# A change to a kernel

A Trainium2 kernel in raw Bass for eight cores. Each change is traced through the code before it is run; then its result is given, and at the end why.

## The inputs

From the reference program:

~~~python
kernel_name = 'mk_seq_postln_d1_jaxref_1024_aa1f2e'
def setup_inputs(seed: int = 0):
    np.random.seed(seed)
    _w = jnp.asarray
    def _L0_attn_setup():
        import jax, jax.numpy as jnp
        import numpy as np
        B, T, D = (8, 2048, 1024)
        K_SIZE = 1024
        key = jax.random.key(seed)
        ks = jax.random.split(key, 4)
        s = 0.02
        return {'minibatch': jax.random.normal(ks[0], (B, T, D), dtype=jnp.float32), 'Wq': jax.random.normal(ks[1], (D, K_SIZE), dtype=jnp.float32) * s, 'bq': jnp.zeros((K_SIZE,), dtype=jnp.float32), 'Wk': jax.random.normal(ks[2], (D, K_SIZE), dtype=jnp.float32) * s, 'bk': jnp.zeros((K_SIZE,), dtype=jnp.float32), 'Wv': jax.random.normal(ks[3], (D, D), dtype=jnp.float32) * s, 'bv': jnp.zeros((D,), dtype=jnp.float32)}
    _L0_attn_in = _L0_attn_setup()
    def _L0_ffn_setup():
        import jax, jax.numpy as jnp
        import numpy as np
        D_MODEL = 1024
        M = 64
        INNER = 16
        key = jax.random.key(seed)
        ks = jax.random.split(key, 9)
        def init(k, shape, fan_in):
            bound = 1.0 / np.sqrt(fan_in)
            return jax.random.uniform(k, shape, jnp.float32, -bound, bound)
        x = jax.random.normal(ks[0], (16, 4096, D_MODEL), dtype=jnp.float32)
        Win = init(ks[1], (D_MODEL, M), D_MODEL)
        bin_ = init(ks[2], (M,), D_MODEL)
        W1 = init(ks[3], (M, INNER), 1)
        b1 = init(ks[4], (M, INNER), 1)
        W2 = init(ks[5], (M, INNER), INNER)
        b2 = init(ks[6], (M,), INNER)
        Wout = init(ks[7], (M, D_MODEL), M)
        bout = init(ks[8], (D_MODEL,), M)
        return {'x': x, 'Win': Win, 'bin_': bin_, 'W1': W1, 'b1': b1, 'W2': W2, 'b2': b2, 'Wout': Wout, 'bout': bout}
    _L0_ffn_in = _L0_ffn_setup()
    _d = {
        "L0_attn_minibatch": _L0_attn_in["minibatch"],
        "L0_attn_Wq": _L0_attn_in["Wq"],
        "L0_attn_bq": _L0_attn_in["bq"],
        "L0_attn_Wk": _L0_attn_in["Wk"],
        "L0_attn_bk": _L0_attn_in["bk"],
        "L0_attn_Wv": _L0_attn_in["Wv"],
        "L0_attn_bv": _L0_attn_in["bv"],
        "L0_ffn_Win": _L0_ffn_in["Win"],
        "L0_ffn_bin_": _L0_ffn_in["bin_"],
        "L0_ffn_W1": _L0_ffn_in["W1"],
        "L0_ffn_b1": _L0_ffn_in["b1"],
        "L0_ffn_W2": _L0_ffn_in["W2"],
        "L0_ffn_b2": _L0_ffn_in["b2"],
        "L0_ffn_Wout": _L0_ffn_in["Wout"],
        "L0_ffn_bout": _L0_ffn_in["bout"],
    }
    _x0 = _d["L0_attn_minibatch"]
    _d["L0_attn_minibatch"] = jax.random.normal(jax.random.fold_in(jax.random.key(seed), 1), (8, 2048, 1024), dtype=_x0.dtype)
    del _x0
    return _d
~~~

## The kernel

This version passes the check below.

~~~python
import numpy as np
import concourse.bass as bass
import concourse.mybir as mybir
from concourse.bass_utils import run_bass_kernel_spmd
from contextlib import ExitStack
F32 = mybir.dt.float32
BF16 = mybir.dt.bfloat16
AF = mybir.ActivationFunctionType
ALU = mybir.AluOpType
AX = mybir.AxisListType
T, D = 2048, 1024
NT, NDC = 16, 8
M, INNER = 64, 16
NXS = 8
VS = D + M
CW = [T - 128 * jc for jc in range(NT)]
COFF = [sum(CW[:jc]) for jc in range(NT)]
PTOT = sum(CW)
NCH = [2 if w > 1024 else 1 for w in CW]
CH0 = [sum(NCH[:jc]) for jc in range(NT)]
LATE = 12
NRA = 5
BANK6, BANK7 = 6 * 512, 7 * 512
def chunk(jc, c):
    return COFF[jc] + 1024 * c, min(1024, CW[jc] - 1024 * c)
def big_slots():
    slot, n = {}, 0
    for s in range(LATE):
        for c in range(NCH[s]):
            slot["s", s, c] = n % 3
            n += 1
        slot["k", 4 + s] = n % 3
        n += 1
        if s >= 1:
            slot["r", s - 1] = n % 3
            n += 1
        if s >= 3:
            slot["o", s - 3] = n % 3
            n += 1
    slot["o", 9] = 2
    for s in range(LATE, NT + 1):
        if s < NT:
            slot["s", s, 0] = 2
        slot["r", s - 1] = s % 2
        slot["o", s - 2] = 2
    slot["o", 15] = 1
    return slot
SLOT = big_slots()
BASE = [0, 1024, 2048]
def build_nc(debug=False):
    nc = bass.Bass("TRN2", target_bir_lowering=False)
    def din(name, shape):
        return nc.dram_tensor(name, shape, F32, kind="ExternalInput").ap()
    x_h = din("x", [T, D])
    xt_h = din("xt", [D, T])
    wqT_h = din("wqT", [D, D])
    wkT_h = din("wkT", [D, D])
    wv_h = din("wv", [D, D])
    wvT_h = din("wvT", [D, D])
    bq_h = din("bqT", [128, 8])
    bk_h = din("bkT", [128, 8])
    bv_h = din("bvT", [128, 8])
    bvb_h = din("bvb", [128, D])
    win_h = din("win", [D, M])
    bin_h = din("bin2", [128, 1])
    w1c_h = din("w1c", [128, 8])
    b1c_h = din("b1c", [128, 8])
    w2d_h = din("w2d", [128, 8 * M])
    b2c_h = din("b2c", [M, 1])
    wout_h = din("wout", [M, D])
    boutr_h = din("boutr", [1, D])
    mask_h = din("mask", [128, 128])
    ident_h = din("ident", [128, 128])
    z_h = nc.dram_tensor("z", [T, D], F32, kind="ExternalOutput").ap()
    left, right, sems = ExitStack(), ExitStack(), ExitStack()
    def sbl(name, shape, dtype):
        return left.enter_context(nc.sbuf_tensor(name + "_sb", shape, dtype, side="left"))
    def sem(name):
        return sems.enter_context(nc.semaphore(name))
    ps = left.enter_context(nc.psum_tensor("ps", [128, 4096], F32))
    xT = sbl("xT", [128, NDC * T], BF16)
    Kp = sbl("Kp", [128, NDC * T], BF16)
    V = sbl("V", [128, NT * VS], BF16)
    P = sbl("P", [128, PTOT], BF16)
    B = sbl("B", [128, NDC * D], BF16)
    bvb = sbl("bvb", [128, D], BF16)
    mask = sbl("mask", [128, 128], BF16)
    ident = sbl("ident", [128, 128], BF16)
    onesm = sbl("onesm", [128, 128], BF16)
    winc = sbl("winc", [128, NDC * M], BF16)
    winc2 = sbl("winc2", [128, NDC * M], BF16)
    WU = sbl("WU", [128, NDC * 65], BF16)
    w2d = sbl("w2d", [128, 8 * M], BF16)
    wout = sbl("wout", [M + 1, D], BF16)
    w1c = sbl("w1c", [128, 8], F32)
    b1c = sbl("b1c", [128, 8], F32)
    b1x = sbl("b1x", [128, 8], F32)
    bin2 = sbl("bin2", [128, 1], F32)
    b2c = sbl("b2c", [M, 1], F32)
    b2x = sbl("b2x", [M, 1], F32)
    nb1 = sbl("nb1", [128, 8], F32)
    b1h = sbl("b1h", [128, 8], BF16)
    bq = sbl("bq", [128, 8], BF16)
    bk = sbl("bk", [128, 8], BF16)
    bv = sbl("bv", [128, 8], BF16)
    bvw = sbl("bvw", [128, M], F32)
    w_s = sbl("w_s", [128, 8], F32)
    qk_s = sbl("qk_s", [128, 1], F32)
    c_s = sbl("c_s", [128, 16], F32)
    eps = sbl("eps", [128, 1], F32)
    nm0 = sbl("nm0", [128, 16], F32)
    nm1 = sbl("nm1", [128, 16], F32)
    nmr = sbl("nmr", [128, 16], F32)
    eb = sbl("eb", [128, 32], F32)
    S_s = sbl("S_s", [128, 32], F32)
    f0 = sbl("f0", [128, 16], F32)
    St = sbl("St", [128, 16], F32)
    R1 = sbl("R1", [128, 16], F32)
    R0 = sbl("R0", [128, 16], F32)
    ysum = sbl("ysum", [128, 32], F32)
    nmean = sbl("nmean", [128, 32], F32)
    ssq = sbl("ssq", [128, 32], F32)
    lnv = sbl("lnv", [128, 32], F32)
    rstd = sbl("rstd", [128, 32], F32)
    sb2 = sbl("sb2", [128, 2 * 128], BF16)
    gTs = sbl("gTs", [M + 1, 2 * 128], BF16)
    r1 = ExitStack()
    wv = r1.enter_context(nc.sbuf_tensor("wv_sb", [128, NDC * D], BF16, side="right"))
    wkT = r1.enter_context(nc.sbuf_tensor("wkT_sb", [128, NDC * D], BF16, side="right"))
    wqT = r1.enter_context(nc.sbuf_tensor("wqT_sb", [128, NDC * D], BF16, side="right"))
    wvf = Kp[:, :].bitcast(F32)
    x0f = P[:, 0:8192].bitcast(F32)
    wvT = P[:, 8192:16384]
    bvrep = P[:, 16384:17408]
    bkrep = Kp[:, 0:D]
    winf = B[:, 0:2 * NDC * M].bitcast(F32)
    sWv = [sem(f"sWv{k}") for k in range(8)]
    sX0 = [sem(f"sX0_{k}") for k in range(8)]
    sX1 = [sem(f"sX1_{k}") for k in range(4)]
    sX2, sX3, sWk, sWq, sBv, sWvT = sem("sX2"), sem("sX3"), sem("sWk"), sem("sWq"), sem("sBv"), sem("sWvT")
    sCst, sFfn, sFb, sWin, sZst = sem("sCst"), sem("sFfn"), sem("sFb"), sem("sWin"), sem("sZst")
    sXs = [sem(f"sXs{k}") for k in range(NXS)]
    pV, pCs, pB, pW, pU, pK, pVw = (sem("pV"), sem("pCs"), sem("pB"), sem("pW"), sem("pU"),
                                    sem("pK"), sem("pVw"))
    pS, pSp, pR, pT, pG, pO = sem("pS"), sem("pSp"), sem("pR"), sem("pT"), sem("pG"), sem("pO")
    vX0, vV, vRep, vWc, vWu, vU, vVw, vSet, vOne = (
        sem("vX0"), sem("vV"), sem("vRep"), sem("vWc"), sem("vWu"), sem("vU"), sem("vVw"),
        sem("vSet"), sem("vOne"))
    vB1, vH, pB2 = sem("vB1"), sem("vH"), sem("pB2")
    vMax, vMin, vEb, vSum, vRc, vR0, vSc = (sem("vMax"), sem("vMin"), sem("vEb"), sem("vSum"),
                                            sem("vRc"), sem("vR0"), sem("vSc"))
    vY, vNm, vS, vG, vZp, vNm2, vZ = (sem("vY"), sem("vNm"), sem("vS"), sem("vG"), sem("vZp"),
                                      sem("vNm2"), sem("vZ"))
    aWv, aB, aK, aEx, aF0, aSq, aLn, aRs, aH, aSq2, aLn2, aRs2 = (
        sem("aWv"), sem("aB"), sem("aK"), sem("aEx"), sem("aF0"), sem("aSq"), sem("aLn"),
        sem("aRs"), sem("aH"), sem("aSq2"), sem("aLn2"), sem("aRs2"))
    emptied = {}
    def pair(k):
        return ps[:, k * 1024:(k + 1) * 1024]
    csum = ps[:, BANK6:BANK6 + 64]
    bvwp = ps[:, BANK6 + 64:BANK6 + 128]
    wp, up, qkp = BANK6 + 128, BANK6 + 136, BANK6 + 144
    VWP = (2 * 1024, 2 * 1024 + 512, BANK6 + 256)
    VWT = ((0, 7), (7, 7), (14, 2))
    with nc.Block() as block:
        xT3 = xT[:, :].rearrange("p (c t) -> p c t", c=NDC)
        xt3 = xt_h.rearrange("(c p) t -> p c t", p=128)
        V3 = V[:, :].rearrange("p (t v) -> p t v", t=NT)
        WU3 = WU[:, :].rearrange("p (c m) -> p c m", c=NDC)
        @block.gpsimd
        def _(g):
            g.wait_ge(sX0[5], 16)
            g.dma_start(out=bvb[:, :], in_=bvb_h).then_inc(sBv, 16)
            for k in range(4):
                g.dma_start(out=xT3[:, 2 * k:2 * k + 2, 512:1024],
                            in_=xt3[:, 2 * k:2 * k + 2, 512:1024]).then_inc(sX1[k], 16)
            g.dma_start(out=xT3[:, :, 1024:1536], in_=xt3[:, :, 1024:1536]).then_inc(sX2, 16)
            g.dma_start(out=xT3[:, :, 1536:2048], in_=xt3[:, :, 1536:2048]).then_inc(sX3, 16)
            g.dma_start(out=bq[:, :], in_=bq_h).then_inc(sCst, 16)
            g.dma_start(out=bk[:, :], in_=bk_h).then_inc(sCst, 16)
            g.dma_start(out=bv[:, :], in_=bv_h).then_inc(sCst, 16)
            g.dma_start(out=wkT[:, :].rearrange("p (c o) -> p c o", c=NDC),
                        in_=wkT_h.rearrange("(c p) o -> p c o", p=128)).then_inc(sWk, 16)
            g.dma_start(out=wqT[:, :].rearrange("p (c o) -> p c o", c=NDC),
                        in_=wqT_h.rearrange("(c p) o -> p c o", p=128)).then_inc(sWq, 16)
            g.dma_start(out=wvT.rearrange("p (c o) -> p c o", c=NDC),
                        in_=wvT_h.rearrange("(c p) o -> p c o", p=128)).then_inc(sWvT, 16)
            g.dma_start(out=mask[:, :], in_=mask_h).then_inc(sFfn, 16)
            g.dma_start(out=ident[:, :], in_=ident_h).then_inc(sFfn, 16)
            g.dma_start(out=w2d[:, :], in_=w2d_h).then_inc(sFfn, 16)
            g.dma_start(out=wout[0:M, :], in_=wout_h).then_inc(sFfn, 16)
            g.dma_start(out=wout[M:M + 1, :], in_=boutr_h).then_inc(sFfn, 16)
        @block.tensor
        def _(t):
            def vmm(tt, vt, kc, k):
                return t.matmul(ps[:, k * 1024 + vt * 512:k * 1024 + vt * 512 + 512],
                                xT[:, kc * T + tt * 128:kc * T + tt * 128 + 128],
                                wv[:, kc * D + vt * 512:kc * D + vt * 512 + 512],
                                start=(kc == 0), stop=(kc == 7))
            for kc in range(6):
                t.wait_ge(vX0, kc + 1)
                t.wait_ge(aWv, kc + 1)
                for tt in range(4):
                    for vt in range(2):
                        vmm(tt, vt, kc, tt)
            t.wait_ge(vX0, 8)
            t.wait_ge(aWv, 8)
            for tt in range(4):
                for vt in range(2):
                    for kc in (6, 7):
                        ins = vmm(tt, vt, kc, tt)
                ins.then_inc(pV, 1)
            for h in range(2):
                for kc in range(NDC):
                    if h == 0 and kc % 2 == 0:
                        t.wait_ge(sX1[kc // 2], 16)
                    for tt in (4 + 2 * h, 5 + 2 * h):
                        if kc == 0:
                            t.wait_ge(vV, tt - 4 + 1)
                        for vt in range(2):
                            ins = vmm(tt, vt, kc, tt - 4)
                        if kc == 7:
                            ins.then_inc(pV, 1)
            for tt in range(8, 16):
                if tt == 8:
                    t.wait_ge(sX2, 16)
                if tt == 12:
                    t.wait_ge(sX3, 16)
                k = (tt - 8) % 3
                t.wait_ge(vV, 4 + k + 1 if tt < 11 else tt - 3 + 1)
                for vt in range(2):
                    for kc in range(NDC):
                        ins = vmm(tt, vt, kc, k)
                ins.then_inc(pV, 1)
                if tt == 9:
                    t.wait_ge(vV, 8)
                    t.wait_ge(vOne, 2)
                    t.wait_ge(sWin, 16)
                    for kc in range(NDC):
                        ins = t.matmul(csum, onesm[:, :], winc2[:, kc * M:(kc + 1) * M],
                                       start=(kc == 0), stop=(kc == 7))
                    ins.then_inc(pCs, 1)
            t.wait_ge(sWk, 16)
            t.wait_ge(sWq, 16)
            t.wait_ge(sCst, 48)
            t.wait_ge(vWc, 1)
            for dc in range(NDC):
                k = (8 + dc) % 3
                if dc < 3:
                    t.wait_ge(vV, 14 + dc)
                else:
                    t.wait_ge(aB, dc - 2)
                for h in range(2):
                    for kc in range(NDC):
                        o = k * 1024 + h * 512
                        ins = t.matmul(ps[:, o:o + 512],
                                       wkT[:, kc * D + dc * 128:kc * D + dc * 128 + 128],
                                       wqT[:, kc * D + h * 512:kc * D + h * 512 + 512],
                                       start=(kc == 0), stop=(kc == 7))
                ins.then_inc(pB, 1)
                for kc in range(NDC):
                    t.matmul(ps[:, wp + dc:wp + dc + 1],
                             wqT[:, kc * D + dc * 128:kc * D + dc * 128 + 128],
                             bk[:, kc:kc + 1], start=(kc == 0), stop=(kc == 7))
                for kc in range(NDC):
                    t.matmul(ps[:, up + dc:up + dc + 1],
                             wkT[:, kc * D + dc * 128:kc * D + dc * 128 + 128],
                             bq[:, kc:kc + 1], start=(kc == 0), stop=(kc == 7))
            t.wait_ge(vRep, 2)
            for kc in range(NDC):
                t.matmul(ps[:, qkp:qkp + 1], bkrep[:, kc * 128:(kc + 1) * 128],
                         bq[:, kc:kc + 1], start=(kc == 0), stop=(kc == 7))
            t.wait_ge(vWc, 2)
            for kc in range(NDC):
                ins = t.matmul(bvwp, bvrep[:, kc * 128:(kc + 1) * 128],
                               winc[:, kc * M:(kc + 1) * M], start=(kc == 0), stop=(kc == 7))
            ins.then_inc(pW, 1)
            t.wait_ge(sWvT, 16)
            for dc in range(NDC):
                for kc in range(NDC):
                    ins = t.matmul(ps[:, BANK7 + dc * M:BANK7 + (dc + 1) * M],
                                   wvT[:, kc * D + dc * 128:kc * D + dc * 128 + 128],
                                   winc[:, kc * M:(kc + 1) * M], start=(kc == 0), stop=(kc == 7))
            ins.then_inc(pU, 1)
            for u in range(4):
                k = (1, 2, 0, 1)[u]
                if u == 0:
                    t.wait_ge(aB, 8)
                if u == 3:
                    t.wait_ge(aK, 2)
                for h in range(2):
                    oc = 2 * u + h
                    for kc in range(NDC):
                        ins = t.matmul(ps[:, k * 1024 + h * 512:k * 1024 + h * 512 + 512],
                                       B[:, kc * D + oc * 128:kc * D + oc * 128 + 128],
                                       xT[:, kc * T:kc * T + 512],
                                       start=(kc == 0), stop=(kc == 7))
                ins.then_inc(pK, 1)
            t.wait_ge(vU, 2)
            t.wait_ge(aK, 4)
            t.wait_ge(vWu, 4)
            for n in range(3):
                t0, nt = VWT[n]
                for tt in range(t0, t0 + nt):
                    o = VWP[n] + (tt - t0) * 65
                    for kc in range(NDC):
                        ins = t.matmul(ps[:, o:o + 65],
                                       xT[:, kc * T + tt * 128:kc * T + tt * 128 + 128],
                                       WU[:, kc * 65:kc * 65 + 65],
                                       start=(kc == 0), stop=(kc == 7))
                ins.then_inc(pVw, 1)
        emptied[0] = (aK, 6)
        emptied[1] = (aK, 8)
        emptied[2] = (vVw, 4)
        @block.vector
        def _(v):
            v.memset(onesm[:, :], -1.0 / D).then_inc(vOne, 1)
            v.memset(eps[:, :], 1e-5).then_inc(vSet, 1)
            v.memset(gTs[M:M + 1, :], 1.0).then_inc(vSet, 1)
            for kc in range(NDC):
                v.wait_ge(sX0[kc], 16)
                v.tensor_copy(xT3[:, kc, 0:512], x0f[:, kc * 512:(kc + 1) * 512]).then_inc(vX0, 1)
            v.wait_ge(sBv, 16)
            def vevac(tt, k):
                v.wait_ge(pV, tt + 1)
                v.tensor_tensor(V3[:, tt, 0:D], pair(k), bvb[:, :], ALU.add).then_inc(vV, 1)
            for tt in range(4):
                vevac(tt, tt)
            v.wait_ge(sWin, 16)
            v.tensor_copy(winc2[:, :], winf).then_inc(vOne, 1)
            for tt in range(4, 8):
                vevac(tt, tt - 4)
            for tt in range(8, 16):
                vevac(tt, (tt - 8) % 3)
                if tt == 10:
                    v.wait_ge(pCs, 1)
                    v.tensor_tensor(winc[:, :].rearrange("p (c m) -> p c m", c=NDC),
                                    winf.rearrange("p (c m) -> p c m", c=NDC),
                                    csum.unsqueeze(1).to_broadcast([128, NDC, M]),
                                    ALU.add).then_inc(vWc, 1)
                    v.wait_ge(vWc, 1)
                    v.tensor_scalar(winc2[:, :], winc[:, :], 2.0, None, ALU.mult).then_inc(vWc, 1)
            v.wait_ge(sFb, 64)
            v.scalar_tensor_tensor(b1x[:, :], w1c[:, :], bin2[:, 0:1], b1c[:, :],
                                   ALU.mult, ALU.add).then_inc(vB1, 1)
            v.wait_ge(vB1, 1)
            v.tensor_scalar(nb1[:, :], b1x[:, :], -1.0, None, ALU.mult).then_inc(vB1, 1)
            v.tensor_copy(b1h[:, :], b1x[:, :]).then_inc(vB1, 1)
            v.wait_ge(sCst, 48)
            v.tensor_copy(bkrep.rearrange("p (c m) -> p c m", c=NDC),
                          bk[:, :].unsqueeze(2).to_broadcast([128, NDC, 128])).then_inc(vRep, 1)
            v.tensor_copy(bvrep.rearrange("p (c m) -> p c m", c=NDC),
                          bv[:, :].unsqueeze(2).to_broadcast([128, NDC, 128])).then_inc(vRep, 1)
            v.wait_ge(pW, 1)
            v.tensor_copy(w_s[:, :], ps[:, wp:wp + 8]).then_inc(vWu, 1)
            v.tensor_copy(WU3[:, :, 64:65], ps[:, up:up + 8].unsqueeze(2)).then_inc(vWu, 1)
            v.tensor_copy(qk_s[:, :], ps[:, qkp:qkp + 1]).then_inc(vWu, 1)
            v.tensor_copy(bvw[:, :], bvwp).then_inc(vWu, 1)
            v.wait_ge(pU, 1)
            v.tensor_copy(WU3[:, :, 0:M],
                          ps[:, BANK7:BANK7 + 512].rearrange("p (c m) -> p c m", c=NDC)
                          ).then_inc(vU, 2)
            v.wait_ge(vWu, 4)
            for n in range(3):
                t0, nt = VWT[n]
                src = ps[:, VWP[n]:VWP[n] + nt * 65].rearrange("p (t m) -> p t m", t=nt)
                v.wait_ge(pVw, n + 1)
                v.tensor_scalar(c_s[:, t0:t0 + nt].unsqueeze(2), src[:, :, 64:65], qk_s[:, 0:1],
                                None, ALU.add).then_inc(vVw, 1)
                v.tensor_tensor(V3[:, t0:t0 + nt, D:VS], src[:, :, 0:M],
                                bvw[:, :].unsqueeze(1).to_broadcast([128, nt, M]),
                                ALU.add).then_inc(vVw, 1)
        def k_evac(a, n, k):
            nt, u = n // 4, n % 4
            a.wait_ge(pK, n + 1)
            for h in range(2):
                oc = 2 * u + h
                a.activation(Kp[:, oc * T + nt * 512:oc * T + nt * 512 + 512],
                             ps[:, k * 1024 + h * 512:k * 1024 + h * 512 + 512],
                             AF.Identity, bias=w_s[:, oc:oc + 1], scale=1.0).then_inc(aK, 1)
        @block.scalar
        def _(a):
            for kc in range(NDC):
                a.wait_ge(sWv[kc], 16)
                a.activation(wv[:, kc * D:(kc + 1) * D], wvf[:, kc * D:(kc + 1) * D],
                             AF.Identity).then_inc(aWv, 1)
            for dc in range(NDC):
                a.wait_ge(pB, dc + 1)
                a.activation(B[:, dc * D:(dc + 1) * D], pair((8 + dc) % 3),
                             AF.Identity).then_inc(aB, 1)
            a.wait_ge(vWu, 1)
            for u in range(4):
                k_evac(a, u, (1, 2, 0, 1)[u])
        @block.sync
        def _(s):
            for kc in range(NDC):
                s.dma_start(out=wvf[:, kc * D:(kc + 1) * D],
                            in_=wv_h[kc * 128:(kc + 1) * 128, :]).then_inc(sWv[kc], 16)
                s.dma_start(out=x0f[:, kc * 512:(kc + 1) * 512],
                            in_=xt_h[kc * 128:(kc + 1) * 128, 0:512]).then_inc(sX0[kc], 16)
            s.dma_start(out=winf.rearrange("p (c m) -> p c m", c=NDC),
                        in_=win_h.rearrange("(c p) m -> p c m", p=128)).then_inc(sWin, 16)
            s.dma_start(out=w1c[:, :], in_=w1c_h).then_inc(sFb, 16)
            s.dma_start(out=b1c[:, :], in_=b1c_h).then_inc(sFb, 16)
            s.dma_start(out=bin2[:, :], in_=bin_h).then_inc(sFb, 16)
            s.dma_start(out=b2c[:, :], in_=b2c_h).then_inc(sFb, 16)
        r1.close()
        def sbr(name, shape, dtype):
            return right.enter_context(nc.sbuf_tensor(name + "_sb", shape, dtype, side="right"))
        xs = sbr("xs", [128, NXS * D], F32)
        HT = sbr("HT", [128, 2 * D], BF16)
        junk = sbr("junk", [128, D], BF16)
        def xsl(it):
            return xs[:, (it % NXS) * D:(it % NXS + 1) * D]
        sp_ps = ps[:, BANK6:BANK6 + M]
        st_ps = ps[:, BANK7:BANK7 + 128]
        s2_ps = ps[:, BANK6 + 128:BANK6 + 256]
        def sb_tok(it):
            return sb2[:, (it % 2) * 128:(it % 2 + 1) * 128]
        g_ps = ps[0:M, BANK7 + 128:BANK7 + 256]
        @block.tensor
        def _(t):
            def into(k, done):
                t.wait_ge(*emptied[k])
                emptied[k] = done
            def score(jc, c):
                off, w = chunk(jc, c)
                i0 = jc * 128 + 1024 * c
                k = SLOT["s", jc, c]
                into(k, (aEx, CH0[jc] + c + 1))
                if c == 0 and jc % 4 == 0:
                    t.wait_ge(aK, 2 * jc + 8)
                for s0 in range(0, w, 512):
                    sw = min(512, w - s0)
                    diag = c == 0 and s0 == 0
                    for kc in range(NDC):
                        ins = t.matmul(ps[:, BASE[k] + s0:BASE[k] + s0 + sw],
                                       Kp[:, kc * T + jc * 128:kc * T + jc * 128 + 128],
                                       xT[:, kc * T + i0 + s0:kc * T + i0 + s0 + sw],
                                       start=(kc == 0), stop=(kc == 7 and not diag))
                    if diag:
                        ins = t.matmul(ps[:, BASE[k]:BASE[k] + 128], ident[:, :], mask[:, :],
                                       start=False, stop=True)
                ins.then_inc(pS, 1)
            def kprime(n):
                nt, u = n // 4, n % 4
                k = SLOT["k", n]
                into(k, (aK, 2 * n + 2))
                for h in range(2):
                    oc = 2 * u + h
                    for kc in range(NDC):
                        ins = t.matmul(ps[:, k * 1024 + h * 512:k * 1024 + h * 512 + 512],
                                       B[:, kc * D + oc * 128:kc * D + oc * 128 + 128],
                                       xT[:, kc * T + nt * 512:kc * T + nt * 512 + 512],
                                       start=(kc == 0), stop=(kc == 7))
                ins.then_inc(pK, 1)
            def read_s(it):
                if it == 0:
                    t.wait_ge(vVw, 6)
                else:
                    t.wait_ge(vS, it)
                for kc in range(NDC):
                    t.matmul(sp_ps, xT[:, kc * T + it * 128:kc * T + it * 128 + 128],
                             winc2[:, kc * M:(kc + 1) * M], start=(kc == 0), stop=False)
                for jc in range(it + 1):
                    o = COFF[jc] + (it - jc) * 128
                    ins = t.matmul(sp_ps, P[:, o:o + 128], V[:, jc * VS + D:(jc + 1) * VS],
                                   start=False, stop=(jc == it))
                ins.then_inc(pSp, 1)
            def read_v(it, vt, lo, hi):
                k = SLOT["r", it]
                if vt == 0 and lo == 0:
                    into(k, (vY, it + 1))
                for jc in range(lo, hi):
                    if vt == 0 and jc == it:
                        t.wait_ge(vSc, CH0[it] + NCH[it])
                    o = COFF[jc] + (it - jc) * 128
                    ins = t.matmul(ps[:, k * 1024 + vt * 512:k * 1024 + vt * 512 + 512],
                                   P[:, o:o + 128],
                                   V[:, jc * VS + vt * 512:jc * VS + vt * 512 + 512],
                                   start=(jc == 0), stop=(jc == it))
                if vt == 1 and hi == it + 1:
                    ins.then_inc(pR, 1)
            def ffn_t(it):
                t.wait_ge(vS, it + 1)
                if it == 0:
                    t.wait_ge(vB1, 4)
                t.matmul(s2_ps, sb_tok(it), ident[:, :], start=True, stop=True)
                t.matmul(st_ps, sb_tok(it), ident[:, :], start=True, stop=True).then_inc(pT, 1)
            def ffn_g(it):
                t.wait_ge(aH, NRA * (it + 1))
                t.wait_ge(vH, (8 - NRA) * (it + 1))
                for k in range(8):
                    ins = t.matmul(g_ps, w2d[:, k * M:(k + 1) * M],
                                   HT[:, (it % 2) * D + k * 128:(it % 2) * D + (k + 1) * 128],
                                   start=(k == 0), stop=(k == 7))
                ins.then_inc(pG, 1)
            def ffn_o(it):
                k = SLOT["o", it]
                t.wait_ge(vG, it + 1)
                into(k, (vZp, it + 1))
                for vt in range(2):
                    ins = t.matmul(ps[:, k * 1024 + vt * 512:k * 1024 + vt * 512 + 512],
                                   gTs[:, (it % 2) * 128:(it % 2 + 1) * 128],
                                   wout[:, vt * 512:(vt + 1) * 512], start=True, stop=True)
                ins.then_inc(pO, 1)
            t.wait_ge(sFfn, 16 * 5)
            t.wait_ge(vSet, 2)
            t.wait_ge(vB1, 3)
            for k in range(NRA, 8):
                ins = t.matmul(ps[0:M, BANK7:BANK7 + 1], w2d[:, k * M:(k + 1) * M], b1h[:, k:k + 1],
                               start=(k == NRA), stop=(k == 7))
            ins.then_inc(pB2, 1)
            for s in range(LATE):
                for c in range(NCH[s]):
                    score(s, c)
                kprime(4 + s)
                if s == LATE - 1:
                    ffn_g(s - 3)
                if s >= 1:
                    read_v(s - 1, 0, 0, s)
                if s == LATE - 1:
                    ffn_o(s - 3)
                    ffn_t(s - 2)
                elif s >= 3:
                    ffn_g(s - 3)
                if s >= 1:
                    read_v(s - 1, 1, 0, s)
                if s == LATE - 1:
                    ffn_g(s - 2)
                if s >= 1:
                    read_s(s - 1)
                if s == LATE - 1:
                    ffn_o(s - 2)
                else:
                    if s >= 3:
                        ffn_o(s - 3)
                    if s >= 2:
                        ffn_t(s - 2)
            for s in range(LATE, NT + 1):
                read_v(s - 1, 0, 0, s)
                if s < NT:
                    score(s, 0)
                ffn_t(s - 2)
                read_v(s - 1, 1, 0, s)
                ffn_g(s - 2)
                read_s(s - 1)
                ffn_o(s - 2)
            ffn_t(15)
            ffn_g(15)
            ffn_o(15)
        @block.vector
        def _(v):
            def smax(jc, c):
                off, w = chunk(jc, c)
                n = CH0[jc] + c
                b = BASE[SLOT["s", jc, c]]
                v.wait_ge(pS, n + 1)
                dst = (nm0, nm1)[c]
                v.tensor_reduce(dst[:, jc:jc + 1], ps[:, b:b + w],
                                AX.X, ALU.max, negate=True).then_inc(vMax, 1)
                if c == 1:
                    v.wait_ge(vMax, n + 1)
                    v.tensor_tensor(nmr[:, jc:jc + 1], nm0[:, jc:jc + 1], nm1[:, jc:jc + 1],
                                    ALU.min).then_inc(vMin, 1)
                    v.wait_ge(vMin, jc + 1)
                    src = nmr
                else:
                    v.wait_ge(vMax, n + 1)
                    src = nm0
                if jc == 0 and c == 0:
                    v.wait_ge(vVw, 6)
                v.scalar_tensor_tensor(eb[:, 2 * jc + c:2 * jc + c + 1], src[:, jc:jc + 1],
                                       c_s[:, jc:jc + 1], c_s[:, jc:jc + 1],
                                       ALU.subtract, ALU.add).then_inc(vEb, 1)
            def scale(jc):
                if NCH[jc] == 2:
                    v.wait_ge(aF0, jc + 1)
                    v.wait_ge(aEx, CH0[jc] + 2)
                    v.scalar_tensor_tensor(St[:, jc:jc + 1], S_s[:, 2 * jc:2 * jc + 1],
                                           f0[:, jc:jc + 1], S_s[:, 2 * jc + 1:2 * jc + 2],
                                           ALU.mult, ALU.add).then_inc(vSum, 1)
                    v.wait_ge(vSum, jc + 1)
                    v.reciprocal(R1[:, jc:jc + 1], St[:, jc:jc + 1]).then_inc(vRc, 1)
                    v.wait_ge(vRc, jc + 1)
                    v.tensor_tensor(R0[:, jc:jc + 1], R1[:, jc:jc + 1], f0[:, jc:jc + 1],
                                    ALU.mult).then_inc(vR0, 1)
                    off, w = chunk(jc, 1)
                    v.tensor_scalar(P[:, off:off + w], P[:, off:off + w], R1[:, jc:jc + 1],
                                    1.0 / 32.0, ALU.mult, ALU.mult).then_inc(vSc, 1)
                    v.wait_ge(vR0, jc + 1)
                    off, w = chunk(jc, 0)
                    v.tensor_scalar(P[:, off:off + w], P[:, off:off + w], R0[:, jc:jc + 1],
                                    1.0 / 32.0, ALU.mult, ALU.mult).then_inc(vSc, 1)
                else:
                    v.wait_ge(aEx, CH0[jc] + 1)
                    v.reciprocal(R1[:, jc:jc + 1], S_s[:, 2 * jc:2 * jc + 1]).then_inc(vRc, 1)
                    v.wait_ge(vRc, jc + 1)
                    off, w = chunk(jc, 0)
                    v.tensor_scalar(P[:, off:off + w], P[:, off:off + w], R1[:, jc:jc + 1],
                                    1.0 / 32.0, ALU.mult, ALU.mult).then_inc(vSc, 1)
            def resid(it):
                v.wait_ge(sXs[it % NXS], 16 * (it // NXS + 1))
                v.wait_ge(pR, it + 1)
                v.scalar_tensor_tensor(xsl(it), xsl(it), 2.0, pair(SLOT["r", it]),
                                       ALU.mult, ALU.add,
                                       accum_out=ysum[:, it:it + 1]).then_inc(vY, 1)
                v.wait_ge(vY, it + 1)
                v.tensor_scalar(nmean[:, it:it + 1], ysum[:, it:it + 1], -1.0 / D, None,
                                ALU.mult).then_inc(vNm, 1)
            def sev(it):
                v.wait_ge(aRs, it + 1)
                v.wait_ge(pSp, it + 1)
                if it >= 2:
                    v.wait_ge(pT, it - 1)
                v.tensor_scalar(sb_tok(it).rearrange("p (h m) -> p h m", h=2),
                                sp_ps.unsqueeze(1).to_broadcast([128, 2, M]),
                                rstd[:, it:it + 1], None, ALU.mult).then_inc(vS, 1)
            def gev(it):
                v.wait_ge(pG, it + 1)
                if it >= 2:
                    v.wait_ge(pO, it - 1)
                v.tensor_scalar(gTs[0:M, (it % 2) * 128:(it % 2) * 128 + 128], g_ps,
                                b2x[:, 0:1], None, ALU.add).then_inc(vG, 1)
            def vrelu(it):
                v.wait_ge(pT, it + 1)
                if it >= 2:
                    v.wait_ge(pG, it - 1)
                for k in range(NRA, 8):
                    v.tensor_scalar(HT[:, (it % 2) * D + k * 128:(it % 2) * D + (k + 1) * 128],
                                    s2_ps, w1c[:, k:k + 1], nb1[:, k:k + 1],
                                    ALU.mult, ALU.max).then_inc(vH, 1)
            def zpre(it):
                v.wait_ge(pO, it + 1)
                v.scalar_tensor_tensor(xsl(it), xsl(it), rstd[:, it:it + 1],
                                       pair(SLOT["o", it]), ALU.mult, ALU.add,
                                       accum_out=ysum[:, 16 + it:17 + it]).then_inc(vZp, 1)
                v.wait_ge(vZp, it + 1)
                v.tensor_scalar(nmean[:, 16 + it:17 + it], ysum[:, 16 + it:17 + it], -1.0 / D,
                                None, ALU.mult).then_inc(vNm2, 1)
            def norm2(it):
                v.wait_ge(aRs2, it + 1)
                v.tensor_scalar(xsl(it), xsl(it), nmean[:, 16 + it:17 + it],
                                rstd[:, 16 + it:17 + it], ALU.add, ALU.mult).then_inc(vZ, 1)
            v.wait_ge(pB2, 1)
            v.tensor_tensor(b2x[:, :], b2c[:, :], ps[0:M, BANK7:BANK7 + 1],
                            ALU.add).then_inc(vB1, 1)
            v.wait_ge(vB1, 4)
            for s in range(LATE):
                if s >= 3:
                    vrelu(s - 3)
                if s >= 2:
                    resid(s - 2)
                if s >= 4:
                    zpre(s - 4)
                smax(s, 0)
                if s >= 2:
                    sev(s - 2)
                if NCH[s] == 2:
                    smax(s, 1)
                if s == LATE - 1:
                    gev(s - 3)
                if s >= 4:
                    norm2(s - 4)
                scale(s)
                if s == LATE - 1:
                    vrelu(s - 2)
                    zpre(s - 3)
                    gev(s - 2)
                elif s >= 3:
                    gev(s - 3)
            for s in range(LATE, NT + 1):
                resid(s - 2)
                zpre(s - 3)
                sev(s - 2)
                vrelu(s - 2)
                if s < NT:
                    smax(s, 0)
                norm2(s - 4)
                if s < NT:
                    scale(s)
                gev(s - 2)
            resid(15)
            zpre(14)
            sev(15)
            vrelu(15)
            norm2(13)
            gev(15)
            zpre(15)
            norm2(14)
            norm2(15)
        @block.scalar
        def _(a):
            def sexp(jc, c):
                off, w = chunk(jc, c)
                n = CH0[jc] + c
                b = BASE[SLOT["s", jc, c]]
                a.wait_ge(vEb, n + 1)
                a.activation(P[:, off:off + w], ps[:, b:b + w], AF.Exp,
                             bias=eb[:, 2 * jc + c:2 * jc + c + 1], scale=1.0,
                             accum_out=S_s[:, 2 * jc + c:2 * jc + c + 1]).then_inc(aEx, 1)
                if c == 1:
                    a.activation(f0[:, jc:jc + 1], nm0[:, jc:jc + 1], AF.Exp,
                                 bias=nmr[:, jc:jc + 1], scale=-1.0).then_inc(aF0, 1)
            def stat1(it):
                a.wait_ge(vNm, it + 1)
                if it >= 1:
                    a.wait_ge(aSq, it)
                a.activation(junk[:, :], xsl(it), AF.Square, bias=nmean[:, it:it + 1],
                             scale=1.0, accum_out=ssq[:, it:it + 1]).then_inc(aSq, 1)
                a.wait_ge(aSq, it + 1)
                a.activation(lnv[:, it:it + 1], ssq[:, it:it + 1], AF.Ln,
                             bias=eps[:, 0:1], scale=1.0 / D).then_inc(aLn, 1)
                a.wait_ge(aLn, it + 1)
                a.activation(rstd[:, it:it + 1], lnv[:, it:it + 1], AF.Exp,
                             scale=-0.5).then_inc(aRs, 1)
            def stat2(it):
                a.wait_ge(vNm2, it + 1)
                if it >= 1:
                    a.wait_ge(aSq2, it)
                a.activation(junk[:, :], xsl(it), AF.Square, bias=nmean[:, 16 + it:17 + it],
                             scale=1.0, accum_out=ssq[:, 16 + it:17 + it]).then_inc(aSq2, 1)
                a.wait_ge(aSq2, it + 1)
                a.activation(lnv[:, 16 + it:17 + it], ssq[:, 16 + it:17 + it], AF.Ln,
                             bias=eps[:, 0:1], scale=1.0 / D).then_inc(aLn2, 1)
                a.wait_ge(aLn2, it + 1)
                a.activation(rstd[:, 16 + it:17 + it], lnv[:, 16 + it:17 + it], AF.Exp,
                             scale=-0.5).then_inc(aRs2, 1)
            def relu(it):
                a.wait_ge(pT, it + 1)
                if it >= 2:
                    a.wait_ge(pG, it - 1)
                for k in range(NRA):
                    a.activation(HT[:, (it % 2) * D + k * 128:(it % 2) * D + (k + 1) * 128],
                                 st_ps, AF.Relu, bias=b1x[:, k:k + 1],
                                 scale=w1c[:, k:k + 1]).then_inc(aH, 1)
            a.wait_ge(vSet, 1)
            a.wait_ge(vB1, 4)
            for s in range(LATE):
                if s >= 3:
                    relu(s - 3)
                if s >= 2:
                    stat1(s - 2)
                sexp(s, 0)
                if s >= 4:
                    stat2(s - 4)
                if NCH[s] == 2:
                    sexp(s, 1)
                k_evac(a, 4 + s, SLOT["k", 4 + s])
                if s == LATE - 1:
                    relu(s - 2)
                    stat2(s - 3)
            for s in range(LATE, NT):
                stat1(s - 2)
                relu(s - 2)
                sexp(s, 0)
                stat2(s - 3)
            stat1(14)
            relu(14)
            stat2(13)
            stat1(15)
            relu(15)
            stat2(14)
            stat2(15)
        @block.sync
        def _(s):
            s.wait_ge(pU, 1)
            for it in range(NXS):
                s.dma_start(out=xsl(it), in_=x_h[it * 128:(it + 1) * 128, :]
                            ).then_inc(sXs[it], 16)
            for it in range(NT):
                s.wait_ge(vZ, it + 1)
                s.dma_start(out=z_h[it * 128:(it + 1) * 128, :], in_=xsl(it)).then_inc(sZst, 16)
                if it + NXS < NT:
                    s.wait_ge(sZst, 16 * (it + 1))
                    s.dma_start(out=xsl(it + NXS),
                                in_=x_h[(it + NXS) * 128:(it + NXS + 1) * 128, :]
                                ).then_inc(sXs[it % NXS], 16)
            s.wait_ge(sZst, 16 * NT)
    right.close()
    left.close()
    sems.close()
    return nc
def _host_layout(inputs):
    f32 = np.float32
    def get(name):
        return np.asarray(inputs[name], dtype=f32)
    def by_half(a):
        return a.reshape(M, 8, 2).transpose(2, 0, 1).reshape(128, 8)
    w2d = np.zeros((2, M, 8, M), dtype=f32)
    rows = np.arange(M)
    w2 = by_half(get("L0_ffn_W2")).reshape(2, M, 8)
    for hh in range(2):
        w2d[hh, rows, :, rows] = w2[hh]
    at = np.arange(128)
    d = {
        "wqT": get("L0_attn_Wq").T,
        "wkT": get("L0_attn_Wk").T,
        "wv": get("L0_attn_Wv"),
        "wvT": get("L0_attn_Wv").T,
        "bqT": get("L0_attn_bq").reshape(8, 128).T,
        "bkT": get("L0_attn_bk").reshape(8, 128).T,
        "bvT": get("L0_attn_bv").reshape(8, 128).T,
        "bvb": np.broadcast_to(get("L0_attn_bv")[None, :], (128, D)),
        "win": get("L0_ffn_Win"),
        "bin2": np.tile(get("L0_ffn_bin_").reshape(M, 1), (2, 1)),
        "w1c": by_half(get("L0_ffn_W1")),
        "b1c": by_half(get("L0_ffn_b1")),
        "w2d": w2d.reshape(128, 8 * M),
        "b2c": get("L0_ffn_b2").reshape(M, 1),
        "wout": get("L0_ffn_Wout"),
        "boutr": get("L0_ffn_bout").reshape(1, D),
        "mask": np.where(at[None, :] >= at[:, None], f32(0.0), f32(-1e30)),
        "ident": np.eye(128, dtype=f32),
    }
    return {k: np.ascontiguousarray(a) for k, a in d.items()}
def kernel(**inputs):
    xfull = np.ascontiguousarray(np.asarray(inputs["L0_attn_minibatch"], dtype=np.float32))
    shared = _host_layout(inputs)
    nc = build_nc()
    in_maps = []
    for b in range(8):
        m = dict(shared)
        m["x"] = np.ascontiguousarray(xfull[b])
        m["xt"] = np.ascontiguousarray(xfull[b].T)
        in_maps.append(m)
    res = run_bass_kernel_spmd(nc, in_maps, core_ids=list(range(8)))
    return np.stack([np.asarray(r["z"], dtype=np.float32) for r in res.results], axis=0)
~~~

## The check

Each version is built for the chip and then run in the instruction-level simulator with its race detector on. The run must end, and the outputs must be finite and agree with the reference within bounds. A version can fail by a data race, a semaphore race, a deadlock, NaN or inf, wrong values, a read of memory that it has not written, or a refusal by the build. The simulator fills memory that was never written with NaN and refuses most reads of bytes that still belong to an earlier tile.

## Change 1, to the kernel above

~~~diff
--- before.py
+++ after.py
@@ -154,6 +154,8 @@
     aWv, aB, aK, aEx, aF0, aSq, aLn, aRs, aH, aSq2, aLn2, aRs2 = (
         sem("aWv"), sem("aB"), sem("aK"), sem("aEx"), sem("aF0"), sem("aSq"), sem("aLn"),
         sem("aRs"), sem("aH"), sem("aSq2"), sem("aLn2"), sem("aRs2"))
+    pRh, pOh, vBn, vMv = sem("pRh"), sem("pOh"), sem("vBn"), sem("vMv")
+    vRh, vZh = sem("vRh"), sem("vZh")
     emptied = {}
     def pair(k):
         return ps[:, k * 1024:(k + 1) * 1024]
@@ -410,6 +412,8 @@
         xs = sbr("xs", [128, NXS * D], F32)
         HT = sbr("HT", [128, 2 * D], BF16)
         junk = sbr("junk", [128, D], BF16)
+        bst = sbr("bst", [128, 2, 12], F32)
+        mv = sbr("mv", [128, 2, 2], F32)
         def xsl(it):
             return xs[:, (it % NXS) * D:(it % NXS + 1) * D]
         sp_ps = ps[:, BANK6:BANK6 + M]
@@ -481,6 +485,8 @@
                                    start=(jc == 0), stop=(jc == it))
                 if vt == 1 and hi == it + 1:
                     ins.then_inc(pR, 1)
+                if it == 15 and vt == 0:
+                    ins.then_inc(pRh, 1)
             def ffn_t(it):
                 t.wait_ge(vS, it + 1)
                 if it == 0:
@@ -503,7 +509,19 @@
                     ins = t.matmul(ps[:, k * 1024 + vt * 512:k * 1024 + vt * 512 + 512],
                                    gTs[:, (it % 2) * 128:(it % 2 + 1) * 128],
                                    wout[:, vt * 512:(vt + 1) * 512], start=True, stop=True)
+                    if it == 15 and vt == 0:
+                        ins.then_inc(pOh, 1)
                 ins.then_inc(pO, 1)
+            def ffn_g_last(it):
+                for n, k in enumerate((0, 5, 1, 6, 2, 7, 3, 4)):
+                    if k < NRA:
+                        t.wait_ge(aH, NRA * it + k + 1)
+                    else:
+                        t.wait_ge(vH, (8 - NRA) * it + k - NRA + 1)
+                    ins = t.matmul(g_ps, w2d[:, k * M:(k + 1) * M],
+                                   HT[:, (it % 2) * D + k * 128:(it % 2) * D + (k + 1) * 128],
+                                   start=(n == 0), stop=(n == 7))
+                ins.then_inc(pG, 1)
             t.wait_ge(sFfn, 16 * 5)
             t.wait_ge(vSet, 2)
             t.wait_ge(vB1, 3)
@@ -547,7 +565,7 @@
                 read_s(s - 1)
                 ffn_o(s - 2)
             ffn_t(15)
-            ffn_g(15)
+            ffn_g_last(15)
             ffn_o(15)
         @block.vector
         def _(v):
@@ -638,6 +656,36 @@
                 v.wait_ge(vZp, it + 1)
                 v.tensor_scalar(nmean[:, 16 + it:17 + it], ysum[:, 16 + it:17 + it], -1.0 / D,
                                 None, ALU.mult).then_inc(vNm2, 1)
+            def half(a, h):
+                return a[:, h * 512:(h + 1) * 512]
+            def resid_half(it, h):
+                if h == 0:
+                    v.wait_ge(sXs[it % NXS], 16 * (it // NXS + 1))
+                    v.wait_ge(pRh, 1)
+                else:
+                    v.wait_ge(pR, it + 1)
+                v.scalar_tensor_tensor(half(xsl(it), h), half(xsl(it), h), 2.0,
+                                       half(pair(SLOT["r", it]), h),
+                                       ALU.mult, ALU.add).then_inc(vRh, 1)
+                v.wait_ge(vRh, h + 1)
+                v.bn_stats(bst[:, 0, 6 * h:6 * h + 6], half(xsl(it), h)).then_inc(vBn, 1)
+            def zpre_half(it, h):
+                if h == 0:
+                    v.wait_ge(pOh, 1)
+                else:
+                    v.wait_ge(pO, it + 1)
+                v.scalar_tensor_tensor(half(xsl(it), h), half(xsl(it), h), rstd[:, it:it + 1],
+                                       half(pair(SLOT["o", it]), h), ALU.mult, ALU.add
+                                       ).then_inc(vZh, 1)
+                v.wait_ge(vZh, h + 1)
+                v.bn_stats(bst[:, 1, 6 * h:6 * h + 6], half(xsl(it), h)).then_inc(vBn, 1)
+            def moments(n):
+                v.wait_ge(vBn, 2 * n + 2)
+                v.bn_aggr(mv[:, n, :], bst[:, n, :]).then_inc(vMv, 1)
+            def norm2_half(it, h):
+                v.wait_ge(aRs2, it + 1)
+                v.tensor_scalar(half(xsl(it), h), half(xsl(it), h), mv[:, 1, 0:1],
+                                rstd[:, 16 + it:17 + it], ALU.subtract, ALU.mult).then_inc(vZ, 1)
             def norm2(it):
                 v.wait_ge(aRs2, it + 1)
                 v.tensor_scalar(xsl(it), xsl(it), nmean[:, 16 + it:17 + it],
@@ -679,16 +727,22 @@
                 norm2(s - 4)
                 if s < NT:
                     scale(s)
-                gev(s - 2)
-            resid(15)
-            zpre(14)
+                    gev(s - 2)
+            resid_half(15, 0)
+            resid_half(15, 1)
+            moments(0)
+            gev(14)
             sev(15)
             vrelu(15)
+            zpre(14)
+            gev(15)
             norm2(13)
-            gev(15)
-            zpre(15)
+            zpre_half(15, 0)
+            zpre_half(15, 1)
+            moments(1)
             norm2(14)
-            norm2(15)
+            norm2_half(15, 0)
+            norm2_half(15, 1)
         @block.scalar
         def _(a):
             def sexp(jc, c):
@@ -726,6 +780,14 @@
                 a.wait_ge(aLn2, it + 1)
                 a.activation(rstd[:, 16 + it:17 + it], lnv[:, 16 + it:17 + it], AF.Exp,
                              scale=-0.5).then_inc(aRs2, 1)
+            def root(it, n, sLn, sRs):
+                a.wait_ge(vMv, n + 1)
+                a.activation(lnv[:, 16 * n + it:16 * n + it + 1], mv[:, n, 1:2], AF.Ln,
+                             bias=eps[:, 0:1], scale=1.0).then_inc(sLn, 1)
+                a.wait_ge(sLn, it + 1)
+                a.activation(rstd[:, 16 * n + it:16 * n + it + 1],
+                             lnv[:, 16 * n + it:16 * n + it + 1], AF.Exp,
+                             scale=-0.5).then_inc(sRs, 1)
             def relu(it):
                 a.wait_ge(pT, it + 1)
                 if it >= 2:
@@ -758,10 +820,10 @@
             stat1(14)
             relu(14)
             stat2(13)
-            stat1(15)
+            root(15, 0, aLn, aRs)
             relu(15)
             stat2(14)
-            stat2(15)
+            root(15, 1, aLn2, aRs2)
         @block.sync
         def _(s):
             s.wait_ge(pU, 1)
@@ -769,6 +831,12 @@
                 s.dma_start(out=xsl(it), in_=x_h[it * 128:(it + 1) * 128, :]
                             ).then_inc(sXs[it], 16)
             for it in range(NT):
+                if it == NT - 1:
+                    for h in range(2):
+                        s.wait_ge(vZ, it + h + 1)
+                        s.dma_start(out=z_h[it * 128:(it + 1) * 128, h * 512:(h + 1) * 512],
+                                    in_=xsl(it)[:, h * 512:(h + 1) * 512]).then_inc(sZst, 16)
+                    break
                 s.wait_ge(vZ, it + 1)
                 s.dma_start(out=z_h[it * 128:(it + 1) * 128, :], in_=xsl(it)).then_inc(sZst, 16)
                 if it + NXS < NT:
@@ -776,7 +844,7 @@
                     s.dma_start(out=xsl(it + NXS),
                                 in_=x_h[(it + NXS) * 128:(it + NXS + 1) * 128, :]
                                 ).then_inc(sXs[it % NXS], 16)
-            s.wait_ge(sZst, 16 * NT)
+            s.wait_ge(sZst, 16 * (NT + 1))
     right.close()
     left.close()
     sems.close()
~~~

### Trace

1. The diff, hunk by hunk.
 - New semaphores pRh, pOh, vBn, vMv, vRh, vZh.
 - New SBUF tiles `bst` [128,2,12] and `mv` [128,2,2] F32, 96 + 16 bytes per partition.
 - `read_v`: for it == 15, vt == 0, the last matmul increments pRh.
 - `ffn_o`: for it == 15 the first half increments pOh. New `ffn_g_last`, with one wait per k, writes `g_ps` in bank 7.
 - `ffn_g(15)` becomes `ffn_g_last(15)`.
 - New vector helpers `resid_half`, `zpre_half`, `moments`, `norm2_half`.
 - Vector tail: `gev(14)` moves out of the s = 16 trip to after `moments(0)`; the tail is reordered and tile 15 goes by halves.
 - New scalar `root`, replacing `stat1(15)` and `stat2(15)`.
 - Sync: tile 15 is stored in two halves, and the final count is 16 * 17.

2. Space and new tiles. Growth is 112 bytes per partition, which is small. `bst[:, 0, 0:6]` and `[6:12]` are written by the two `bn_stats` before `bn_aggr`, because `moments(0)` waits vBn 2. For n = 1 the wait is vBn 4, after four increments in total from one in-order engine. `mv` is written by `bn_aggr`, and `root` waits vMv n + 1. No byte is read before its writer.

3. `resid_half` against the PE. `SLOT["r", 15]` is set at s = 16 as 16 % 2 = 0, so tile 15 uses banks 0 and 1. pRh fires on the jc = 15 matmul of vt = 0, the last write to bank 0. Is the PE then writing the bank that is being read? vt = 1 goes to bank 1, and `ffn_t(14)` writes banks 6 and 7. Half 0 reads bank 0 only; half 1 waits pR 16. The banks stay disjoint.

4. Does a removed increment starve a wait? vY now ends at 15, while `into(0, (vY, 16))` has been stored. The next `into` after that is `ffn_o(14)` on slot 2, then `ffn_o(15)` on slot 1, whose stored wait is (vY, 15) from `read_v(14)`; `resid(14)` supplies it. Slot 0 is not claimed again. The stored (vZp, 16) of slot 1 is also never waited on. vNm 16, aSq 16, vNm2 16 and aSq2 16 lose their increments together with their waits, since `stat1(15)` and `stat2(15)` are gone.

5. Tail order as a possible cycle. PE at s = 16: `read_v(15, 0)`, `ffn_t(14)`, `read_v(15, 1)`, `ffn_g(14)`, `read_s(15)`, `ffn_o(14)`, `ffn_t(15)`, `ffn_g_last(15)`, `ffn_o(15)`. Vector at s = 16: `resid(14)`, `zpre(13)`, `sev(14)`, `vrelu(14)`, `norm2(12)`, then the tail. `resid_half(15, 1)` needs pR 16, which the PE gives after `ffn_t(14)`; that needs vS 15, already given by `sev(14)`. `gev(14)` needs pG 15, and `ffn_g(14)` needs aH 75 and vH 45, given by `relu(14)` and `vrelu(14)`. `ffn_o(14)` needs vG 15, which comes after `moments(0)`, and the PE work that `moments(0)` depends on is all earlier.
 Scalar: `stat2(13)` needs vNm2 14 from `zpre(13)`; `root(15, 0)` needs vMv 1 and makes aRs 16; `sev(15)` needs aRs 16 and pSp 16. `relu(15)` follows on pT 16. `zpre(14)` needs pO 15, and `stat2(14)` then has vNm2 15. `gev(15)` needs pG 16, `ffn_o(15)` needs vG 16, and `root(15, 1)` needs vMv 2. There is no cycle.

6. Final store. vZ receives 15 whole-tile increments, then two halves: 16 and 17. Sync waits `it + h + 1` = 16, then 17. sZst counts 15 + 2 = 17 stores, matching `16 * (NT + 1)`. The halves are disjoint columns.

7. Arithmetic of `root`. The old form was Ln(ssq / D + eps), with ssq taken about the mean; the new one is Ln(var + eps), with var in `mv[:, n, 1:2]` and scale 1.0. `norm2_half` subtracts `mv[:, 1, 0:1]`, while the old code added the negative mean. Tile 15 writes rstd columns 15 and 31, as before. The Trainium skill does not say what operand forms `bn_stats` takes; 512 inputs and 6 outputs per half form a consistent pair with the 12-wide `bn_aggr` input. Same-engine reads wait on vRh, vZh, vBn, or on aRs2, which implies `mv` is complete.

8. `zpre_half`. `SLOT["o", 15]` = 1, banks 2 and 3. pOh fires on the matmul into bank 2, and the PE then writes bank 3. Half 0 reads bank 2 only and half 1 waits pO 16. Disjoint again.

9. `ffn_g_last`, by hand for it = 15. At n = 0, k = 0, the wait is `aH >= 5 * 15 + 0 + 1` = 76, met when the first of the five `relu(15)` activations completes. The matmul then writes `g_ps = ps[0:M, BANK7 + 128:BANK7 + 256]`: bank 7, partitions 0 to 63. The remaining four activations of `relu(15)` still read `st_ps = ps[:, BANK7:BANK7 + 128]`: bank 7, partitions 0 to 127. Does anything order activation k = 1 before this matmul? Only aH 77 would, and the PE waits for that at n = 2. The old `ffn_g` waited `aH >= NRA * (it + 1)` = 80 before its first write to the bank, so that one wait protected both HT and the bank. The replacement protects HT per slice and leaves the bank open.

10. Do disjoint columns save it? The Trainium skill's PSUM page says that two engines in the same bank and 32-partition quadrant at once collide whatever the address, a TensorE write against a ScalarE read included. Quadrants 0 and 1 are shared. The scalar queue has no wait between its five activations, so k = 1 starts about when aH reaches 76. Later matmuls repeat this: n = 2 (k = 1) after aH 77 meets activations k = 2 to 4, and n = 4 after aH 78 meets 3 and 4. The n = 1 wait on vH 46 delays n = 2 but orders nothing against the scalar reads. The kernel's own layout keeps `s2_ps` in bank 6 and `st_ps` in bank 7 so that `vrelu` and `relu` do not share a bank.

11. The vector side of the same function: `vrelu(15)` reads `s2_ps` in bank 6, while `ffn_g_last` writes bank 7, so there is no conflict. `gev(14)`, the other reader of bank 7, finishes before `ffn_o(14)` through vG 15, ahead of `ffn_t(15)`. `gev(15)` waits pG 16.

12. Weighing. Counts, slots and values close, and no deadlock was found. The one open place is bank 7 in the last FFN tile: a PE write to `g_ps`, admitted at aH 76, against ScalarE reads of `st_ps` that run up to aH 80, with no ordering between them. The overlap is to be expected on nearly every schedule. The forecast is that the race detector reports a PSUM bank conflict there.

Verdict before the run: it fails with a data race (chance of passing: 7 in 100).

### Result

The version failed with a data race.

~~~text
PsumBankConflict: PSUM bank conflict (core 0): PE WRITE(ps) and the earlier Activation READ(ps) both use PSUM bank 7, partitions 0-31, and nothing orders them: the earlier instruction is Activation instruction #249 and engine PE is only synchronized with Activation instructions through #245.
Prior Instruction I-3524 : ACT Activation out=[dt.bfloat16@HT_sb_set+1536:[[2048, 128], [1, 128]]] in=[dt.float32@ps_set+3584:[[4096, 128], [1, 128]], dt.float32@b1x_sb_set+4:[[8, 128], [1, 1]], dt.float32@w1c_sb_set+4:[[8, 128], [1, 1]], 0] func=ActivationFunctionType.Relu  update:S[aH]++1
Current Instruction I-2489 :  PE Matmult out=[dt.float32@ps_set+3712:[[4096, 64], [1, 128]]] in=[dt.bfloat16@HT_sb_set+1024:[[2048, 128], [1, 128]], dt.bfloat16@w2d_sb_set:[[512, 128], [1, 64]]] start_tensor_calc=True stop_tensor_calc=False tile_size=(128, 64) tile_position=(0, 0) 
~~~

## Trying a fix

Steps 9 and 10 found this fault: PE I-2489 is the k = 0 matmul into `g_ps` (+3712), admitted at aH 76, and Activation I-3524 is the k = 1 Relu reading `st_ps` (+3584), both in bank 7. Moving tile 15's output to idle bank 0 keeps the per-slice waits; waiting for aH 80 would drop them.

~~~diff
--- before.py
+++ after.py
@@ -519,5 +519,5 @@
                     else:
                         t.wait_ge(vH, (8 - NRA) * it + k - NRA + 1)
-                    ins = t.matmul(g_ps, w2d[:, k * M:(k + 1) * M],
+                    ins = t.matmul(ps[0:M, 0:128], w2d[:, k * M:(k + 1) * M],
                                    HT[:, (it % 2) * D + k * 128:(it % 2) * D + (k + 1) * 128],
                                    start=(n == 0), stop=(n == 7))
@@ -639,5 +639,6 @@
                 if it >= 2:
                     v.wait_ge(pO, it - 1)
-                v.tensor_scalar(gTs[0:M, (it % 2) * 128:(it % 2) * 128 + 128], g_ps,
+                v.tensor_scalar(gTs[0:M, (it % 2) * 128:(it % 2) * 128 + 128],
+                                ps[0:M, 0:128] if it == 15 else g_ps,
                                 b2x[:, 0:1], None, ALU.add).then_inc(vG, 1)
             def vrelu(it):
~~~

Bank 0 is last read by `resid_half(15, 0)`, which precedes `sev(15)` on the vector queue; `ffn_t(15)` waits vS 16 before `ffn_g_last`. `ffn_o(15)` uses banks 2 and 3, `zpre(14)` banks 4 and 5, and the relus banks 6 and 7, so nothing shares bank 0. `gev(15)` reads the same place after pG 16. No count or space changes. The remaining risk is a fault hidden later in the tail, such as the second moments; it looks small. Chance of passing: 90 in 100.

The patched version passed the check.

The run confirms that giving tile 15's `ffn_g_last` output bank 0 removes the conflict in the simulator; the patched version was not run on a chip. It cures the fault and keeps every per-slice wait. The cause's "the k = 1 Relu" is wrong: the Relu is k = 4, since 1536 = 1024 + 4·128. Its "would drop them" holds for the aH waits only; the vH waits could stay. No other place needs mending.

## Why change 1 failed

The rule comes from the Trainium skill's PSUM page: accesses by two engines to one bank and 32-partition quadrant must be kept apart, even on disjoint columns. Before the change, `ffn_g` waited for aH 80, and that one wait protected both the five HT slices that ScalarE writes and the bank.

A chip is exposed too: the page gives `PSUM_COLLISION`, status 1004 and wrong reads when such accesses overlap. Whether they overlap here is not run.

The trace in hindsight. The trace's forecast was right. Steps 9 and 10 decided it: aH 76 against the former 80, and a bank shared whatever the columns. Step 9 asked about activation k = 1 and the message names k = 4; both belong to the four that the trace left unordered.

The recounts hold: aH 75 and vH 45 for `ffn_g(14)`, vH 46 at n = 1, vY ending at 15, vZ 17 and sZst 15 + 2 = 17.

Step 12's "nearly every schedule" and step 10's start time are estimates; the message shows missing order, not simultaneity. The pass of the patched version settles in the simulator the doubts over `bn_stats` operands, the tail order and the halved store. No second fault was named.

To carry over. When one wait for all of a producer's increments is split into one wait per slice, check what else the full count protected, in particular a PSUM bank and quadrant that the consumer writes while the producer's remaining instructions still read it, even at other columns.
